# A change to a kernel

A Trainium2 kernel in raw Bass. Each change is traced through the code before it is run; then its result is given, and at the end why.

## The inputs

From the reference program:

~~~python
kernel_name = 'mk_lm_tower_d4_tok_ids1024_r4_df70fe'
~~~

The reference program's inputs, by name, type and shape:

~~~text
x: int32 [4, 512]
L0_tok_embeddings: float32 [8000, 256]
L0_attn_Wq: float32 [256, 256]
L0_attn_Wk: float32 [64, 256]
L0_attn_Wv: float32 [64, 256]
L0_attn_Wo: float32 [256, 256]
L0_attn_q_gamma: float32 [64]
L0_attn_k_gamma: float32 [64]
L0_ffn_norm1_w: float32 [256]
L0_ffn_w1: float32 [1024, 256]
L0_ffn_act_scale: float32 [1]
L0_ffn_act_bias: float32 [1]
L0_ffn_norm2_w: float32 [1024]
L0_ffn_w2: float32 [256, 1024]
L1_attn_Wq1: float32 [256, 256]
L1_attn_Wq2: float32 [256, 256]
L1_attn_Wk1: float32 [256, 256]
L1_attn_Wk2: float32 [256, 256]
L1_attn_Wv: float32 [256, 512]
L1_attn_Wc: float32 [512, 256]
L1_attn_lq1: float32 [16, 16]
L1_attn_lk1: float32 [16, 16]
L1_attn_lq2: float32 [16, 16]
L1_attn_lk2: float32 [16, 16]
L1_ffn_w_gate: float32 [768, 256]
L1_ffn_w_up: float32 [768, 256]
L1_ffn_w_down: float32 [256, 768]
L2_attn_Wq: float32 [256, 512]
L2_attn_Wkv: float32 [256, 1024]
L2_attn_Wo: float32 [512, 256]
L2_attn_bo: float32 [256]
L2_attn_rel_emb: float32 [32, 8]
L2_ffn_w_gate: float32 [704, 256]
L2_ffn_w_up: float32 [704, 256]
L2_ffn_w_down: float32 [256, 704]
L3_attn_Wq: float32 [256, 256]
L3_attn_bq: float32 [256]
L3_attn_Wk: float32 [256, 256]
L3_attn_bk: float32 [256]
L3_attn_Wv: float32 [256, 256]
L3_attn_bv: float32 [256]
L3_attn_Wo: float32 [256, 256]
L3_attn_bo: float32 [256]
L3_ffn_W_fc: float32 [1024, 256]
L3_ffn_ln_w: float32 [1024]
L3_ffn_ln_b: float32 [1024]
L3_ffn_W_proj: float32 [256, 1024]
~~~

## The kernel

This version passes the check below. Parts that the changes do not touch are left out, as marked.

~~~python
from contextlib import ExitStack
import numpy as np
import concourse.bass as bass
from concourse import mybir
F32 = mybir.dt.float32
BF16 = mybir.dt.bfloat16
I32 = mybir.dt.int32
ALU = mybir.AluOpType
ACT = mybir.ActivationFunctionType
AX = mybir.AxisListType
RMAX = bass.bass_isa.ReduceOp.max
RADD = bass.bass_isa.ReduceOp.add
P = 128
BATCH = 4
SEQ = 512
TOK = BATCH * SEQ
D = 256
KT = D // P
TPB = SEQ // P
NT = TOK // P
VOCAB = 8000
NEG = -1e30
MAGIC = 1.5 * 2.0 ** 23
LN_EPS = 1e-5
class Chain:
    def __init__(self, eng, sem, base=0):
        self.eng, self.sem, self.base, self.n = eng, sem, base, 0
# ... lines 28 to 34 left out
    def sb(self, name, shape, dt=F32):
        return self.stack.enter_context(self.nc.sbuf_tensor(f"{self.tag}_{name}", shape, dt))
    def ps(self, name, shape, dt=F32):
        return self.stack.enter_context(self.nc.psum_tensor(f"{self.tag}_{name}", shape, dt))
    used = []
    def sem(self, name):
        sem = self.stack.enter_context(self.nc.semaphore(f"{self.tag}_{name}"))
        Space.used.append(sem.num)
        return sem
# ... lines 44 to 57 left out
def bcast(ap, axis, shape):
    return ap.unsqueeze(axis).to_broadcast(shape)
# ... lines 60 to 69 left out
class Norm:
# ... lines 71 to 73 left out
        self.half = s.sb("ln_half", [P, NT])
# ... lines 75 to 82 left out
    def moments(self, dve, n=0, parts=1):
        c = Chain(dve, self.chain, n * NORM_STEPS)
        one = slice(n * NT // parts, (n + 1) * NT // parts)
        st, mean, half, var = self.stats[:, one], self.mean[:, one], self.half[:, one], self.var[:, one]
# ... lines 87 to 104 left out
def project_heads(nc, tag, h, ident, ones, stats, v_all, q_dram, k_dram, w, kind, stacks=None):
    with ExitStack() as stack:
# ... lines 107 to 133 left out
        elif rope:
            cos = weight("cos", w["cos"], [P, SEQ])
            sin = weight("sin", w["sin"], [P, SEQ])
            bias = weight("bias", w["bias"], [P, 4])
# ... lines 138 to 173 left out
        with nc.Block() as block:
# ... lines 175 to 203 left out
            def _(dve):
# ... lines 205 to 236 left out
                def norm_rotate(b):
# ... lines 238 to 247 left out
                    cc = bcast(cos[:], 2, [P, TPB, 5, 32])
                    sn = bcast(sin[:], 2, [P, TPB, 5, 32])
# ... lines 250 to 260 left out
                def body(b, last):
                    if not last:
                        normalise(b + 1, False)
                    if rope:
                        n = rotate(b)
                        assert n == ROPE_STEPS, n
                    if norm_rope:
                        n = norm_rotate(b)
                        assert n == NORM_ROPE_STEPS, n
# ... lines 270 to 293 left out
            def _(act):
# ... lines 295 to 307 left out
                def body(b, last):
# ... lines 309 to 326 left out
                    if rope:
                        for f, (_, scale, _, _, bs) in enumerate(mats):
# ... lines 329 to 331 left out
                            act.activation(raw[:, f, :], f_ps[:, f, :], ACT.Identity,
                                           bias=bs).then_inc(raw_ready, 1)
# ... lines 334 to 418 left out
class Stacks:
    ROWS, GU, RING = 96, 8, 4
# ... lines 421 to 440 left out
def attend_flow(nc, tag, h, ident, ident_bf, masks, stats, v_all, stacks, m_dram, w, a):
# ... lines 442 to 447 left out
    GU, RING, LEAD = Stacks.GU, Stacks.RING, 6
# ... lines 449 to 453 left out
    CU = 2 * CL
# ... lines 455 to 459 left out
    OFF = (0, 512, 896, 1152)
# ... lines 461 to 465 left out
    with ExitStack() as stack:
# ... lines 467 to 469 left out
        top = s.sb("top", [P, 2, GU * TPB])
        m_parts = s.sb("m_parts", [GU * TPB, 2, 2, P], BF16)
        o_t = s.sb("o_t", [P, SEQ])
        inv = s.sb("inv", [P, CU, TPB])
# ... lines 474 to 482 left out
        if maps == 2:
            both = s.sb("both", [P, CU, TPB, dv])
# ... lines 485 to 543 left out
        with nc.Block() as block:
# ... lines 545 to 563 left out
            def _(pool):
# ... lines 565 to 574 left out
                for p in range(NP):
                    row = pt[:, p % NB].rearrange("p u (k q) -> p u k q", q=P)
                    for half, diagonal in enumerate((slice(0, 5, 4), slice(7, 10, 2))):
                        for u in range(2):
                            tiles = row[:, u, diagonal, :]
                            pool.wait_ge(exped, 6 * p + 3 + 2 * half + u)
# ... lines 581 to 583 left out
            def _(pe):
# ... lines 585 to 599 left out
                def score(t, step):
# ... lines 601 to 604 left out
                    for u in range(2):
                        at = g % RING, stacks.slot(pl, u)
                        for k, (qb, lo, hi) in enumerate(TILES[step]):
                            ins = pe.matmul(s_ps[:, slot + u, lo:hi], qs[0:ROWS, at[0], at[1], qb * P:(qb + 1) * P],
                                            ks[0:ROWS, at[0], at[1], 0:hi - lo], start=(k == 0), stop=table_mask,
                                            skip_group_check=True)
                    if not table_mask:
                        for u in range(2):
                            lo, hi = ((256, 384), (128, 384), (384, 512))[step]
                            ins = pe.matmul(s_ps[:, slot + u, lo:hi].rearrange("p (a q) -> p a q", q=P), ident_bf[:],
                                            bcast(masks[:, 0, :], 1, [P, (hi - lo) // P, P]), start=False, stop=True,
                                            skip_group_check=True)
                    ins.then_inc(scored, 1)
                def turn_maxima(t):
# ... lines 619 to 621 left out
                    pe.transpose(s_ps[0:GU * TPB, slot, 384:512], top[:, g % 2, :], ident[:]).then_inc(m_turned, 1)
                def turned_scores(p, i):
# ... lines 624 to 629 left out
                    for kb in ((0,), (1,), (2, 3))[i // 2]:
                        lo = 256 if kb == 3 else 0
                        ins = pe.matmul(st_ps[:, n % 3, lo:lo + (TPB - kb) * P],
# ... lines 633 to 636 left out
                def weigh(c, half):
                    pe.wait_ge(blank if c == 0 else finished, max(1, c))
                    for kb in (2 * half, 2 * half + 1):
# ... lines 640 to 648 left out
                    if half == 1:
# ... lines 650 to 706 left out
            def _(act):
# ... lines 708 to 712 left out
                def exponent(p, i):
# ... lines 714 to 717 left out
                    lo, hi = ((0, 512), (512, 896), (896, 1280))[i // 2]
                    act.activation(pt[:, p % NB, i % 2, lo:hi], st_ps[:, n % 3, 0:hi - lo], ACT.Exp).then_inc(exped, 1)
# ... lines 720 to 753 left out
            def _(dve):
# ... lines 755 to 757 left out
                if maps == 2:
# ... lines 759 to 762 left out
                    dve.tensor_reduce(lam_sum[:], lam_prod[:], AX.X, ALU.add).then_inc(lam_ready, 1)
# ... lines 764 to 767 left out
                def maximum(t, step):
# ... lines 769 to 774 left out
                    col = top[:, g % 2, :].rearrange("p (u q) -> p u q", q=TPB)[:, places, :]
                    for qb, lo, hi in TILES[step]:
                        if table_mask:
                            for u in range(2):
                                ins = dve.tensor_tensor_reduce(
                                    out=trash[:, slot // 2, u, lo:hi], in0=s_ps[:, slot + u, lo:hi],
                                    in1=causal[:, SEQ - (hi - lo):SEQ], scale=-1.0, scalar=3e38, op0=ALU.add,
                                    op1=ALU.min, accum_out=col[:, u, qb:qb + 1])
                        else:
                            ins = dve.tensor_reduce(col[:, :, qb], s_ps[:, slot:slot + 2, lo:hi], AX.X, ALU.max,
# ... lines 785 to 796 left out
                def finish(c):
# ... lines 798 to 805 left out
                    k(dve.reciprocal(inv[:], acc[:, :, :, E - 1]))
                    weight = bcast(inv[:], 3, [P, CU, TPB, dv])
                    first = c % CB * CU * dv // maps
                    if maps == 2:
                        head = first // dv
                        second = inv[:].rearrange("p (i m) q -> p i m q", m=2)[:, :, 1, :]
                        k(dve.tensor_tensor(second, second, bcast(lam_less[:, head:head + CL], 2, [P, CL, TPB]),
                                            ALU.mult))
                        k(dve.tensor_tensor(both[:], acc[:, :, :, 0:dv], weight, ALU.mult))
                        each = both[:].rearrange("p (i m) q e -> p i m q e", m=2)
# ... lines 816 to 820 left out
                def last_column(b, k):
                    y = o[:, b % 2, :, CHUNK * dv * k:CHUNK * dv * (k + 1)].rearrange("p q (h e) -> p q h e", e=dv)
                    dve.wait_ge(finished, (PB * b + CHUNK * (k + 1)) // CL)
                    dve.tensor_reduce(y[:, :, :, dv - 1], y[:, :, :, 0:dv - 1], AX.X, ALU.add,
                                      negate=True).then_inc(centred, 1)
                def variance(b, k):
# ... lines 827 to 830 left out
                    g_steps(dve.tensor_reduce(g_var[:, :, hs], g_sq[:], AX.X, ALU.add))
                    dve.tensor_scalar(g_var[:, :, hs], g_var[:, :, hs], 1.0 / dv, LN_EPS, ALU.mult,
                                      ALU.add).then_inc(var_ready, 1)
                def reciprocal_root(b):
# ... lines 835 to 837 left out
                    g_steps(dve.reciprocal(g_rstd[:], g_std[:]))
                    g_steps(dve.tensor_scalar(g_rstd[:], g_rstd[:], 1.0 - w["lambda_init"], None, ALU.mult))
                def scale(i):
# ... lines 841 to 843 left out
                    dve.tensor_tensor(y, y, bcast(g_rstd[:, q, :], 2, [P, heads, dv]), ALU.mult).then_inc(scaled, 1)
# ... lines 845 to 963 left out
def attend_rows(nc, tag, h, ident, stats, v_all, q_all, k_all, table, w, a):
# ... lines 965 to 978 left out
    OFF = [sum(NK[:qb]) for qb in range(TPB)]
    AT = [P * sum(len(r) for r in rows[:kb]) for kb in range(TPB)]
    WIDE = sum(NK)
    SPAN = table.shape[2]
# ... lines 983 to 996 left out
    with ExitStack() as stack:
        s = Space(nc, stack, tag)
        probs = s.sb("probs", [P, 4, WIDE])
        top = s.sb("top", [P, 2, 2, TPB])
        sums = s.sb("sums", [P, 4, 2, TPB])
        pt = s.sb("pt", [P, 2, 2, WIDE])
        inv = s.sb("inv", [P, 2, TPB, 2])
# ... lines 1004 to 1026 left out
        with nc.Block() as block:
# ... lines 1028 to 1032 left out
            def _(pool):
# ... lines 1034 to 1045 left out
                for p in range(NP):
# ... lines 1047 to 1049 left out
                    pool.tensor_copy(wide[:, p % 2], bcast(inv[:, p % 2], 3, [P, TPB, 2, dv])).then_inc(widened, 1)
            @block.tensor
            def _(pe):
                def score(p, k):
# ... lines 1054 to 1057 left out
                    half = slice(u * d, (u + 1) * d)
                    for qb in STEPS[k // 2]:
                        ins = pe.matmul(s_ps[:, n % 4, at:at + NK[qb]], q_all[half, p, qb * P:(qb + 1) * P],
                                        k_all[half, p // PB if shared else p,
# ... lines 1062 to 1071 left out
                def turn(p, k):
# ... lines 1073 to 1077 left out
                    for kb in GROUPS[k % NS]:
                        for qb in rows[kb]:
                            lo = OFF[qb] + (kb - keys[qb][0]) * P
                            ins = pe.transpose(t_ps[:, slot, at:at + P], probs[:, (2 * p + u) % 4, lo:lo + P], ident[:])
# ... lines 1082 to 1130 left out
            def _(act):
                def exponent(p, k):
# ... lines 1133 to 1136 left out
                    for qb in STEPS[k // 2]:
                        row = probs[:, (2 * p + u) % 4, OFF[qb]:OFF[qb] + NK[qb]]
                        act.activation(row, row, ACT.Exp, bias=top[:, p % 2, u, qb:qb + 1], scale=-1.0,
# ... lines 1140 to 1164 left out
            def _(dve):
                def add(p, k):
# ... lines 1167 to 1174 left out
                    for qb in STEPS[k // 2]:
                        head = 0 if table.shape[1] == 1 else p % PB * 2 + u
                        ins = dve.tensor_tensor_reduce(
                            out=probs[:, (2 * p + u) % 4, OFF[qb]:OFF[qb] + NK[qb]], in0=s_ps[:, n % 4, at:at + NK[qb]],
                            in1=table[:, head, SPAN - NK[qb]:SPAN], scale=-1.0, scalar=LARGE, op0=ALU.add, op1=ALU.min,
                            accum_out=top[:, p % 2, u, qb:qb + 1])
# ... lines 1181 to 1191 left out
                def invert(p):
# ... lines 1193 to 1195 left out
                    dve.reciprocal(inv[:, p % 2].rearrange("p q u -> p u q"), sums[:, p % 4]).then_inc(inverted, 1)
# ... lines 1197 to 1228 left out
def front(nc, h, ident, ident_bf, ones, masks, stats, gathered, a, v_all, q_all, k_all, wq, wback):
    H = 1024
    with ExitStack() as stack:
        s = Space(nc, stack, "l0p")
        norm = Norm(s, stats)
        idx, row = s.sb("idx", [P, NT], I32), s.sb("row", [P, NT], I32)
# ... lines 1235 to 1249 left out
        junk, sums, wscale, magic = s.sb("junk", [P, 2 * H]), s.sb("sums", [P, 2]), s.sb("wscale", [P, 2]), s.sb("magic", [P, 1])
# ... lines 1251 to 1263 left out
        with nc.Block() as block:
# ... lines 1265 to 1291 left out
            def _(dve):
                c = Chain(dve, id_chain)
                dve.memset(ones[:], 1.0)
                dve.memset(magic[:], MAGIC)
# ... lines 1296 to 1305 left out
                for n, (angle, part) in enumerate(((cos, 0), (sin, 1), (sin, 0), (cos, 1))):
                    shape = [P, TPB, 5, 32]
                    dve.tensor_tensor(table[:, n], bcast(angle[:], 2, shape),
                                      bcast(gamma[:, :, part:64:2], 1, shape), ALU.mult).then_inc(tabled, 1)
# ... lines 1310 to 1320 left out
                def sums_of_squares(b):
# ... lines 1322 to 1324 left out
                    dve.tensor_reduce(ss[:, b % 2], sq[:, b % 2], AX.X, ALU.add).then_inc(chain, 1)
                    dve.wait_ge(chain, b + 1)
                    dve.tensor_scalar(ss[:, b % 2], ss[:, b % 2], 1.0 / 64, 1e-6, ALU.mult, ALU.add).then_inc(ss_ready, 1)
                def to_unit(b):
                    dve.wait_ge(root_ready, b + 1)
                    dve.reciprocal(rr[:, b % 2], ss_std[:, b % 2]).then_inc(unit, 1)
                    dve.wait_ge(unit, 2 * b + 1)
                    dve.tensor_tensor(raw[:, b % 2], raw[:, b % 2], bcast(rr[:, b % 2], 3, [P, TPB, 5, 64]),
# ... lines 1333 to 1351 left out
                def scale_weights():
# ... lines 1353 to 1355 left out
                    dve.reciprocal(wscale[:], wback[:]).then_inc(w_scaled, 1)
                def cut_weights(n):
                    dve.wait_ge(w_raised, n + 1)
                    dve.tensor_scalar(wf[n][:], wf[n][:], -MAGIC, 1.0, ALU.add, ALU.min).then_inc(w_cut, 1)
# ... lines 1360 to 1375 left out
            def _(act):
# ... lines 1377 to 1416 left out
                def raise_weights(n):
                    act.wait_ge(w_scaled, 2)
                    act.activation(wf[n][:], wf[n][:], ACT.Identity, bias=magic[:],
# ... lines 1420 to 1482 left out
def to_ternary(eng, c, wf, scale, out):
    c(eng.tensor_scalar(wf, wf, scale, MAGIC, ALU.mult, ALU.add))
    c(eng.tensor_scalar(wf, wf, -MAGIC, 1.0, ALU.add, ALU.min))
    return eng.tensor_scalar(out, wf, -1.0, None, ALU.max)
def ffn0(nc, h, ident_bf, stats, wq, wback, a):
    H = 1024
# ... lines 1489 to 1491 left out
    with ExitStack() as stack:
# ... lines 1493 to 1496 left out
        wpart, magic = s.sb("wpart", [P, 2]), s.sb("magic", [P, 1])
# ... lines 1498 to 1504 left out
        top, fac, hss, hstd, hrstd, y_scale = (s.sb("top", [P, 2]), s.sb("fac", [P, 2]), s.sb("hss", [P, 2]),
# ... lines 1506 to 1511 left out
        fac_ready, raised, xq_ready, x_turned, xt_ready = (s.sem("fac_ready"), s.sem("raised"), s.sem("xq_ready"),
                                                           s.sem("x_turned"), s.sem("xt_ready"))
        f_done, relu_ready, sq_ready, act_ready, ss_ready = (s.sem("f_done"), s.sem("relu_ready"), s.sem("sq_ready"),
                                                             s.sem("act_ready"), s.sem("ss_ready"))
        mean_ready, std_ready, weighed_ready, hq_ready = (s.sem("mean_ready"), s.sem("std_ready"),
                                                          s.sem("weighed_ready"), s.sem("hq_ready"))
        h_turned, ht_ready, y_done, added = s.sem("h_turned"), s.sem("ht_ready"), s.sem("y_done"), s.sem("added")
        with nc.Block() as block:
# ... lines 1520 to 1524 left out
            def _(dve):
                dve.memset(magic[:], MAGIC).then_inc(magic_set, 1)
# ... lines 1527 to 1533 left out
                c(dve.reciprocal(ms_rstd[:], ms_std[:]))
                c(dve.tensor_scalar(wpart[:], wback[:], 1.0 / 127, None, ALU.mult))
                dve.wait_ge(ready, 48)
                def front(r):
# ... lines 1538 to 1545 left out
                    c(dve.tensor_tensor(x, x, bcast(n1[:], 1, [P, 2, D]), ALU.mult))
                    c(dve.tensor_reduce(xtop[:], x, AX.X, ALU.max, apply_absolute_value=True))
# ... lines 1548 to 1552 left out
                    c(dve.reciprocal(xfac[:, r % 2], xtop[:]))
                    dve.scalar_tensor_tensor(out=xfac[:, r % 2], in0=xfac[:, r % 2], scalar=127.0, in1=rstd,
                                             op0=ALU.mult, op1=ALU.mult).then_inc(fac_ready, 1)
                def cut_x(r):
                    dve.wait_ge(raised, 2 * r + 2)
                    if r >= 1:
                        dve.wait_ge(x_turned, r)
                    dve.tensor_scalar(xq[:], xn[:, r % 2], -MAGIC, 127.0, ALU.add, ALU.min).then_inc(xq_ready, 1)
                def weigh(r):
                    c = Chain(dve, back_chain, r * BACK)
                    dve.wait_ge(act_ready, r + 1)
                    if r >= 1:
                        dve.wait_ge(hq_ready, r)
                    dve.tensor_tensor(weighed[:], act_h[:, r % 2], bcast(n2[:], 1, [P, 2, H]),
                                      ALU.mult).then_inc(weighed_ready, 1)
                    dve.wait_ge(weighed_ready, r + 1)
                    c(dve.tensor_reduce(top[:], weighed[:], AX.X, ALU.max, apply_absolute_value=True))
# ... lines 1570 to 1572 left out
                def cut_h(r):
                    c = Chain(dve, back_chain, r * BACK + 1)
                    dve.wait_ge(std_ready, r + 1)
                    dve.reciprocal(hrstd[:], hstd[:])
                    c(dve.scalar_tensor_tensor(out=top[:], in0=hstd[:], scalar=1e-5, in1=top[:], op0=ALU.mult, op1=ALU.max))
                    c(dve.reciprocal(fac[:], top[:]))
                    dve.scalar_tensor_tensor(out=y_scale[:, r % 2], in0=top[:], scalar=wpart[:, 1:2], in1=hrstd[:],
                                             op0=ALU.mult, op1=ALU.mult)
                    c(dve.tensor_scalar(fac[:], fac[:], 127.0, None, ALU.mult))
                    for t in range(2):
                        ins = dve.tensor_scalar(weighed[:, t, :], weighed[:, t, :], fac[:, t:t + 1], MAGIC, ALU.mult,
                                                ALU.add)
                    c(ins)
                    if r >= 1:
                        dve.wait_ge(h_turned, r)
                    dve.tensor_scalar(hq[:], weighed[:], -MAGIC, 127.0, ALU.add, ALU.min).then_inc(hq_ready, 1)
# ... lines 1589 to 1613 left out
            def _(act):
# ... lines 1615 to 1619 left out
                def raise_x(r):
                    act.wait_ge(fac_ready, r + 1)
                    for t in range(2):
                        x = xn[:, r % 2, t, :]
                        act.activation(x, x, ACT.Identity, bias=magic[:], scale=xfac[:, r % 2, t:t + 1]).then_inc(raised, 1)
# ... lines 1625 to 1636 left out
                def affine_part(r):
# ... lines 1638 to 1640 left out
                    act.activation(act_h[:, r % 2], hidden[:], ACT.Identity, bias=affine[:, 1:2],
                                   scale=affine[:, 0:1]).then_inc(act_ready, 1)
                def mean_square(r):
                    act.wait_ge(act_ready, r + 1)
# ... lines 1645 to 1654 left out
                def turn_h(r):
                    act.wait_ge(h_turned, r + 1)
# ... lines 1657 to 1675 left out
            def _(pe):
# ... lines 1677 to 1695 left out
                def turn_h(r):
# ... lines 1697 to 1703 left out
                    ins.then_inc(h_turned, 1)
# ... lines 1705 to 1723 left out
def ffn1(nc, h, ident, stats, a, bias_dram, table):
    HID = 768
    IT = HID // P
    BLOCK = 32
    NW = 3
    FLAT = IT * D
# ... lines 1730 to 1735 left out
    with ExitStack() as stack:
# ... lines 1737 to 1752 left out
        tops = s.sb("tops", [P, 4, IT])
        top, alltop = s.sb("top", [P, 5]), s.sb("alltop", [P, 5])
        scale, inv, factor = s.sb("scale", [P, 5]), s.sb("inv", [P, 5]), s.sb("factor", [P, 3])
        magic, back = s.sb("magic", [P, 1]), s.sb("back", [P, 1])
# ... lines 1757 to 1773 left out
        X, GATE, UP, GATED, O = range(5)
        with nc.Block() as block:
# ... lines 1776 to 1787 left out
            def _(pool):
# ... lines 1789 to 1793 left out
                pool.memset(magic[:], MAGIC).then_inc(magic_set, 1)
                pool.memset(back[:], -MAGIC).then_inc(magic_set, 1)
                for n in range(5):
                    pool.wait_ge(topped, n + 1)
                    pool.partition_all_reduce(alltop[:, n:n + 1], top[:, n:n + 1], P, RMAX).then_inc(alltopped, 1)
            @block.vector
            def _(dve):
# ... lines 1801 to 1803 left out
                def cut_weights(n):
                    v = raw[n].rearrange("p (b e) -> p b e", e=BLOCK)
                    shape = [P, FLAT // BLOCK, BLOCK]
                    dve.wait_ge(loaded, 16 * NW)
                    w(dve.tensor_reduce(wtop[:], v, AX.X, ALU.max, apply_absolute_value=True))
                    w(dve.tensor_scalar(wtop[:], wtop[:], 1.0 / 7, 1e-12, ALU.mult, ALU.max))
                    w(dve.reciprocal(winv[:], wtop[:]))
                    w(dve.tensor_tensor(v, v, bcast(winv[:], 2, shape), ALU.mult))
                    w(dve.tensor_scalar(raw[n], raw[n], MAGIC, -MAGIC, ALU.add, ALU.add))
                    w(dve.tensor_scalar(raw[n], raw[n], 7.0, -8.0, ALU.min, ALU.max))
                    dve.tensor_tensor(v, v, bcast(wtop[:], 2, shape), ALU.mult).then_inc(w_cut, 1)
                    dve.wait_ge(w_cut, n + 1)
                def scales(n, unit=None):
# ... lines 1817 to 1821 left out
                    ins = dve.reciprocal(inv[:, one], scale[:, one])
                    if unit is not None:
                        c(ins)
                        ins = dve.tensor_scalar(inv[:, one], inv[:, one], unit, None, ALU.mult)
                    ins.then_inc(scaled, 1)
                    dve.wait_ge(scaled, n + 1)
                def gate_top(f):
                    dve.wait_ge(copied, 2 * f + 2)
                    return dve.tensor_reduce(tops[:, 0, f:f + 1], gate[:, f, :], AX.X, ALU.max,
                                             apply_absolute_value=True)
# ... lines 1832 to 1834 left out
                dve.tensor_reduce(top[:, X:X + 1], flat, AX.X, ALU.max, apply_absolute_value=True).then_inc(topped, 1)
                cut_weights(0)
                scales(X)
                for b in range(BATCH):
                    part = xn[:, b * TPB:(b + 1) * TPB, :]
                    c(dve.tensor_scalar(part, part, inv[:, X:X + 1], MAGIC, ALU.mult, ALU.add))
                    dve.tensor_scalar(part, part, -MAGIC, 32767.0, ALU.add, ALU.min).then_inc(xs_ready, 1)
# ... lines 1842 to 1848 left out
                dve.tensor_reduce(top[:, GATE:GATE + 1], tops[:, 0, :], AX.X, ALU.max).then_inc(topped, 1)
                scales(GATE)
                for f in range(IT):
                    g, sg = gate[:, f, :], sig[:, f % 2, :]
                    dve.wait_ge(copied, GROUPS + 2 * f + 2)
                    ins = dve.tensor_reduce(tops[:, 1, f:f + 1], up[:, f, :], AX.X, ALU.max, apply_absolute_value=True)
                    if f == IT - 1:
                        c(ins)
                        dve.tensor_reduce(top[:, UP:UP + 1], tops[:, 1, :], AX.X, ALU.max).then_inc(topped, 1)
# ... lines 1858 to 1864 left out
                    ins = dve.tensor_reduce(tops[:, 2, f:f + 1], g, AX.X, ALU.max, apply_absolute_value=True)
                c(ins)
                dve.tensor_reduce(top[:, GATED:GATED + 1], tops[:, 2, :], AX.X, ALU.max).then_inc(topped, 1)
                def cut_up(f):
                    dve.wait_ge(up_scaled, f + 1)
                    u = up[:, f, :]
                    dve.tensor_scalar(u, u, -MAGIC, None, ALU.add).then_inc(up_cut, 1)
# ... lines 1872 to 1875 left out
                for f in range(IT):
# ... lines 1877 to 1881 left out
                    dve.scalar_tensor_tensor(out=g, in0=g, scalar=-MAGIC, in1=up[:, f, :], op0=ALU.add,
                                             op1=ALU.mult).then_inc(multiplied, 1)
                    dve.wait_ge(multiplied, f + 1)
                    ins = dve.tensor_reduce(tops[:, 3, f:f + 1], g, AX.X, ALU.max, apply_absolute_value=True)
                c(ins)
                dve.tensor_reduce(top[:, O:O + 1], tops[:, 3, :], AX.X, ALU.max).then_inc(topped, 1)
                scales(O, factor[:, 0:1])
                def cut_o(n):
                    dve.wait_ge(o_scaled, n + 1)
                    dve.tensor_scalar(cut[n % AHEAD], cut[n % AHEAD], -MAGIC, None, ALU.add).then_inc(o_ready, 1)
# ... lines 1892 to 1907 left out
            def _(act):
# ... lines 1909 to 1924 left out
                def copy(m):
                    f, half = m // 2 % IT, m % 2
                    act.wait_ge(done, m + 1)
                    act.activation((gate if m < GROUPS else up)[:, f, 2 * half * SEQ:2 * (half + 1) * SEQ],
                                   f_ps[:, 2 * half:2 * half + 2, :].rearrange("p a t -> p (a t)"), ACT.Copy,
                                   scale=scale[:, X:X + 1]).then_inc(copied, 1)
# ... lines 1931 to 1942 left out
                for f in range(IT):
                    g = gate[:, f, :]
                    act.activation(g, g, ACT.Identity, bias=magic[:], scale=inv[:, GATE:GATE + 1]).then_inc(gate_scaled, 1)
                    copy(GROUPS + 2 * f + 1)
                    act.wait_ge(gate_scaled, f + 1)
                    act.activation(g, g, ACT.Identity, bias=back[:]).then_inc(gate_cut, 1)
# ... lines 1949 to 1954 left out
                def scale_up(f):
                    act.activation(up[:, f, :], up[:, f, :], ACT.Identity, bias=magic[:],
                                   scale=inv[:, UP:UP + 1]).then_inc(up_scaled, 1)
                def scale_again(f):
                    act.activation(gate[:, f, :], gate[:, f, :], ACT.Identity, bias=magic[:],
                                   scale=inv[:, GATED:GATED + 1]).then_inc(again_scaled, 1)
                def late_cut(f):
                    act.wait_ge(up_cut, f)
                    act.wait_ge(up_scaled, f + 1)
                    act.activation(up[:, f, :], up[:, f, :], ACT.Identity, bias=back[:]).then_inc(up_cut, 1)
# ... lines 1965 to 1976 left out
                for n in range(CHUNKS):
                    if n >= AHEAD:
                        act.wait_ge(y_done, 2 * (n - AHEAD) + 2)
                    act.activation(cut[n % AHEAD], gate[:, :, n * CHUNK:(n + 1) * CHUNK], ACT.Identity, bias=magic[:],
                                   scale=inv[:, O:O + 1]).then_inc(o_scaled, 1)
            @block.tensor
            def _(pe):
# ... lines 1984 to 1993 left out
                def turn_weights(n):
# ... lines 1995 to 1997 left out
                    width = D if n < 2 else HID
# ... lines 1999 to 2020 left out
                def product(m):
                    f, half = m // 2 % IT, m % 2
# ... lines 2023 to 2025 left out
                    for b in (2 * half, 2 * half + 1):
# ... lines 2027 to 2046 left out
                pe.wait_ge(w_copied, 9)
                for n in range(CHUNKS):
                    pe.wait_ge(o_ready, n + 1)
                    for t in range(2):
                        i = 2 * n + t
                        if i >= 4:
                            pe.wait_ge(added, i - 3)
                        for k in range(IT):
                            ins = pe.matmul(f_ps[:, i % 4, 0:D], cut[n % AHEAD][:, k, t * P:(t + 1) * P],
                                            w_down[:, k, :], start=(k == 0), stop=(k == IT - 1))
                        ins.then_inc(y_done, 1)
BELOW = 1.0 - 2.0 ** -22
EXPONENT = 0x7F800000
def cut_fp4(dve, c, x, blocks, top, inv, magic):
    shape = [x.shape[0], blocks, 16]
    v = x.rearrange("p (b e) -> p b e", e=16)
    c(dve.tensor_reduce(top, v, AX.X, ALU.max, apply_absolute_value=True))
    c(dve.tensor_scalar(top, top, 1.0 / 6, 1e-12, ALU.mult, ALU.max))
    c(dve.reciprocal(inv, top))
    c(dve.scalar_tensor_tensor(out=v, in0=v, scalar=BELOW, in1=bcast(inv, 2, shape), op0=ALU.mult, op1=ALU.mult))
    c(dve.tensor_scalar(magic.bitcast(I32), x.bitcast(I32), EXPONENT, None, ALU.bitwise_and))
    c(dve.tensor_scalar(magic, magic, 1.0, MAGIC / 2, ALU.max, ALU.mult))
# ... lines 2069 to 2075 stand in the diff
    LAST = HID - (IT - 1) * P
    BIG = 1536
    with ExitStack() as stack:
        s = Space(nc, stack, "f2")
        norm = Norm(s, stats)
        rg, ru, rd = s.sb("rg", [P, IT, D]), s.sb("ru", [P, IT, D]), s.sb("rd", [P, KT, HID])
        wg, wu, wd = s.sb("wg", [P, KT, HID]), s.sb("wu", [P, KT, HID]), s.sb("wd", [P, IT, D])
        top, inv, magic = s.sb("top", [P, BIG // 16]), s.sb("inv", [P, BIG // 16]), s.sb("magic", [P, BIG])
        less = s.sb("less", [P, NT])
        both = s.sb("both", [P, 2, HID + D])
        xt, act_g, ht = s.sb("xt", [P, KT, P]), s.sb("act_g", [P, HID]), s.sb("ht", [P, IT, P])
        g_ps, u_ps = s.ps("g_ps", [P, 2, SEQ]), s.ps("u_ps", [P, 2, SEQ])
        t_ps, x_ps, y_ps = s.ps("t_ps", [P, 2, SEQ]), s.ps("x_ps", [P, SEQ]), s.ps("y_ps", [P, SEQ])
# ... lines 2089 to 2094 stand in the diff
        SPANS = ((0, SEQ), (SEQ, HID))
        groups = []
        for src, dst in ((rg, wg), (ru, wu)):
            for k in range(KT):
                for o0, o1 in ((0, 4), (4, IT)):
                    blocks = [(src[:, o, k * P:(k + 1) * P] if o < IT - 1 else src[0:LAST, o, k * P:(k + 1) * P],
                               (o - o0) * P, P if o < IT - 1 else LAST, P) for o in range(o0, o1)]
                    groups.append((blocks, dst[:, k, o0 * P:min(o1 * P, HID)], P))
        for k in range(IT):
            rows = P if k < IT - 1 else LAST
            blocks = [(rd[:, o, k * P:k * P + rows], o * P, P, rows) for o in range(KT)]
            groups.append((blocks, wd[0:rows, k, :], rows))
        with nc.Block() as block:
            @block.sync
            def _(sp):
                sp.wait_ge(blank, 2)
                for t, n in ((rg, "L2_wgate"), (ru, "L2_wup")):
                    sp.dma_start(t[:, 0:IT - 1, :], a[n][0:(IT - 1) * P, :].rearrange(
                        "(o p) d -> p o d", p=P)).then_inc(ready, 16)
                    sp.dma_start(t[0:LAST, IT - 1, :], a[n][(IT - 1) * P:HID, :]).then_inc(ready, 16)
                sp.dma_start(rd[:], a["L2_wdown"].rearrange("(o p) d -> p o d", p=P)).then_inc(ready, 16)
            @block.gpsimd
# ... lines 2117 to 2122 stand in the diff
                dve.scalar_tensor_tensor(out=less[:], in0=norm.mean[:], scalar=-1.0, in1=norm.rstd[:], op0=ALU.mult,
                                         op1=ALU.mult).then_inc(less_ready, 1)
                dve.wait_ge(ready, 16 * 5)
                c = Chain(dve, w_chain)
                for n, t in enumerate((rg, ru, rd)):
                    x = t[:].rearrange("p a b -> p (a b)")
                    m = x.shape[1]
# ... lines 2130 to 2162 stand in the diff
            def _(act):
                norm.root(act)
                def normalise(i):
                    if i >= 2:
# ... lines 2167 to 2178 stand in the diff
                        act.activation(xt[:].rearrange("p k t -> p (k t)"), x_ps[:, 0:KT * P],
                                       ACT.Copy).then_inc(xt_ready, 1)
                    if i + 2 < NT:
                        normalise(i + 2)
                    if i >= 2:
                        act.wait_ge(h_turned, i - 1)
                        if i >= 3:
                            act.wait_ge(y_done, i - 2)
                        act.activation(ht[:, 0:4, :].rearrange("p k t -> p (k t)"), t_ps[:, 0, :], ACT.Copy)
                        act.activation(ht[:, 4, :], t_ps[:, 1, 0:P], ACT.Copy)
                        act.activation(ht[0:LAST, 5, :], t_ps[0:LAST, 1, P:2 * P], ACT.Copy).then_inc(ht_ready, 1)
                    if i < NT:
                        act.wait_ge(g_done, i + 1)
                        if i >= 1:
                            act.wait_ge(hid_made, i)
# ... lines 2194 to 2199 stand in the diff
                    pe.wait_ge(w_cut, min(g // 4, 2) + 1)
                    if g >= 2:
                        pe.wait_ge(w_copied, g - 1)
                    for src, at, cols, out_rows in blocks:
                        n = src.shape[0]
                        ins = pe.transpose(t_ps[0:out_rows, g % 2, at:at + cols], src, ident[0:n, 0:n])
                    ins.then_inc(w_turned, 1)
                pe.wait_ge(w_copied, len(groups))
                for i in range(NT + 2):
                    now = both[:, i % 2]
                    pe.wait_ge(cut_done, i + 1)
                    if i < NT:
                        if i >= 1:
                            pe.wait_ge(xt_ready, i)
                        for k in range(KT):
                            ins = pe.transpose(x_ps[:, k * P:(k + 1) * P], now[:, HID + k * P:HID + (k + 1) * P],
                                               ident[:])
                        ins.then_inc(x_turned, 1)
                    if i >= 2:
                        if i >= 3:
                            pe.wait_ge(ht_ready, i - 2)
                        for k in range(IT):
                            rows = P if k < IT - 1 else LAST
                            ins = pe.transpose(t_ps[0:rows, k // 4, (k % 4) * P:(k % 4 + 1) * P],
                                               now[:, k * P:k * P + rows], ident[:])
                        ins.then_inc(h_turned, 1)
                    if i < NT:
                        pe.wait_ge(xt_ready, i + 1)
                        for out, wm, free, done in ((g_ps, wg, act_ready, g_done), (u_ps, wu, hid_made, u_done)):
                            if i >= 1:
                                pe.wait_ge(free, i)
                            for lo, hi in SPANS:
                                for k in range(KT):
                                    ins = pe.matmul(out[:, lo // SEQ, 0:hi - lo], xt[:, k, :], wm[:, k, lo:hi],
# ... lines 2234 to 2244 left out
def ffn3(nc, h, ident, stats, a):
    H = 1024
    HT = H // P
    with ExitStack() as stack:
# ... lines 2249 to 2263 left out
        xn_ready, x_turned, xt_ready, f_done = (s.sem("xn_ready"), s.sem("x_turned"), s.sem("xt_ready"),
# ... lines 2265 to 2267 left out
        h_turned, y_done, added = s.sem("h_turned"), s.sem("y_done"), s.sem("added")
# ... lines 2269 to 2272 left out
        with nc.Block() as block:
# ... lines 2274 to 2284 left out
            def _(dve):
                norm.moments(dve)
                dve.wait_ge(ready, 16 * 3)
                for n, wf in enumerate((w1, w2)):
                    dve.tensor_reduce(sums[:, n:n + 1], wf[:], AX.XY, ALU.add,
                                      apply_absolute_value=True).then_inc(summed, 1)
# ... lines 2291 to 2293 left out
                c(dve.reciprocal(wscale[:], wscale[:]))
                assert c.n == SCALED, c.n
                to_ternary(dve, c, w1[:], wscale[:, 0:1], w1[:]).then_inc(cut_w, 1)
                def front(i):
                    dve.wait_ge(x_turned, i)
                    norm.tile(dve, xn[:], h, i).then_inc(xn_ready, 1)
                def middle(i):
# ... lines 2301 to 2308 left out
                    c(dve.reciprocal(rstd[:], std[:]))
                    dve.wait_ge(h_turned, 2 * i)
# ... lines 2311 to 2313 left out
                    assert c.n == BACK
                def weigh(i):
                    dve.wait_ge(h_turned, 2 * i + 2)
# ... lines 2317 to 2334 left out
            def _(act):
# ... lines 2336 to 2347 left out
                def weigh(i):
                    act.wait_ge(h_turned, 2 * i + 1)
                    for k in range(4):
                        act.activation(ht[:, k, :], h_ps[:, 0, k * P:(k + 1) * P], ACT.Identity,
                                       bias=ln[:, 1, k:k + 1], scale=ln[:, 0, k:k + 1]).then_inc(ht_act, 1)
# ... lines 2353 to 2364 left out
            def _(pe):
                def turn(i, first, mid, late):
                    if late:
# ... lines 2368 to 2370 left out
                        for half in range(2):
                            for k in range(4):
                                ins = pe.transpose(h_ps[:, half, k * P:(k + 1) * P],
                                                   normed[:, (4 * half + k) * P:(4 * half + k + 1) * P], ident[:])
                            ins.then_inc(h_turned, 1)
                    if first:
                        pe.wait_ge(xn_ready, i + 1)
# ... lines 2378 to 2400 left out
def program(nc, a, out):
    Space.used.clear()
    with ExitStack() as stack:
# ... lines 2404 to 2410 left out
        stats = stack.enter_context(nc.sbuf_tensor("row_stats", [P, NT, 6], F32))
# ... lines 2412 to 2456 left out
        attention("l3", "rope", 16, 16, [q], [k],
                  dict(mats=[(a["L3_wq"], 0.25, q), (a["L3_wk"], 1.0, k)], bias=a["L3_bqk"],
# ... lines 2459 to 2468 left out
def _tiles(w):
    k, m = w.shape
# ... lines 2471 to 2489 left out
def kernel(**inputs):
# ... lines 2491 to 2537 left out
    for name, x in arrays.items():
        x = np.ascontiguousarray(x)
        feed[f"in_{name}"] = x
        aps[name] = nc.dram_tensor(f"in_{name}", x.shape, mybir.dt.from_np(x.dtype), kind="ExternalInput").ap()
# ... lines 2542 to 2545 left out
~~~

## The check

Each version is built for the chip and then run in the instruction-level simulator with its race detector on. The run must end, and the outputs must be finite and agree with the reference within bounds. A version can fail by a data race, a semaphore race, a deadlock, NaN or inf, wrong values, a read of memory that it has not written, or a refusal by the build. The simulator fills memory that was never written with NaN and refuses most reads of bytes that still belong to an earlier tile.

## Change 1, to the kernel above

~~~diff
--- before.py
+++ after.py
@@ -2069,7 +2069,18 @@
     c(dve.tensor_tensor(x, x, magic, ALU.add))
     c(dve.tensor_tensor(x, x, magic, ALU.subtract))
     return dve.tensor_tensor(v, v, bcast(top, 2, shape), ALU.mult)
-CUT_STEPS = 8
+BINADES = 0x40800000
+ROUND_STEPS = 6
+def round_fp4(dve, c, x, blocks, top, inv, magic):
+    shape = [x.shape[0], blocks, 16]
+    v = x.rearrange("p (b e) -> p b e", e=16)
+    c(dve.tensor_reduce(top, v, AX.X, ALU.max, apply_absolute_value=True))
+    c(dve.tensor_scalar(top, top, 1.0 / 6, 1e-12, ALU.mult, ALU.max))
+    c(dve.reciprocal(inv, top))
+    c(dve.scalar_tensor_tensor(out=v, in0=v, scalar=BELOW, in1=bcast(inv, 2, shape), op0=ALU.mult, op1=ALU.mult))
+    c(dve.tensor_scalar(magic.bitcast(I32), x.bitcast(I32), BINADES, None, ALU.bitwise_and))
+    c(dve.scalar_tensor_tensor(out=x, in0=magic, scalar=MAGIC / 2, in1=x, op0=ALU.mult, op1=ALU.add))
+    return dve.scalar_tensor_tensor(out=x, in0=magic, scalar=-MAGIC / 2, in1=x, op0=ALU.mult, op1=ALU.add)
 def ffn2(nc, h, ident, stats, a):
     HID = 704
     IT = (HID + P - 1) // P
@@ -2089,6 +2100,8 @@
         ready, blank, w_chain, w_cut, w_turned, w_copied = (s.sem("loaded"), s.sem("blank"), s.sem("w_chain"),
                                                             s.sem("w_cut"), s.sem("w_turned"), s.sem("w_copied"))
         chain, cut_done, x_turned, xt_ready = s.sem("chain"), s.sem("cut_done"), s.sem("x_turned"), s.sem("xt_ready")
+        rounded, raised, half_set = s.sem("rounded"), s.sem("raised"), s.sem("half_set")
+        half, tops = s.sb("half", [P, 1]), s.sb("tops", [P, 2, (HID + D) // 16])
         less_ready, xn_ready, g_done, u_done = s.sem("less_ready"), s.sem("xn_ready"), s.sem("g_done"), s.sem("u_done")
         act_ready, hid_made, h_turned = s.sem("act_ready"), s.sem("hid_made"), s.sem("h_turned")
         ht_ready, y_done, added = s.sem("ht_ready"), s.sem("y_done"), s.sem("added")
@@ -2117,6 +2130,7 @@
             def _(pool):
                 for t in (rg, ru):
                     pool.memset(t[:, IT - 1, :], 0.0).then_inc(blank, 1)
+                pool.memset(half[:], MAGIC / 2).then_inc(half_set, 1)
             @block.vector
             def _(dve):
                 norm.moments(dve)
@@ -2130,33 +2144,42 @@
                     cut_fp4(dve, c, x, m // 16, top[:, 0:m // 16], inv[:, 0:m // 16], magic[:, 0:m]).then_inc(w_cut, 1)
                     dve.wait_ge(w_cut, n + 1)
                 c = Chain(dve, chain)
+                def multiply(i):
+                    dve.wait_ge(act_ready, i - 1)
+                    dve.wait_ge(u_done, i - 1)
+                    if i >= 4:
+                        dve.wait_ge(h_turned, i - 3)
+                    for lo, hi in SPANS:
+                        ins = dve.tensor_tensor(both[:, i % 2, lo:hi], act_g[:, lo:hi], u_ps[:, lo // SEQ, 0:hi - lo],
+                                                ALU.mult)
+                    ins.then_inc(hid_made, 1)
                 for i in range(NT + 4):
                     now = both[:, i % 2]
                     if i >= 4:
                         dve.wait_ge(y_done, i - 3)
                         dve.tensor_tensor(h[:, i - 4, :], h[:, i - 4, :], y_ps[:, 0:D], ALU.add).then_inc(added, 1)
+                    lo, hi = 0 if i >= 2 else HID, HID + D if i < NT else HID
+                    n = hi - lo
+                    if i < NT + 2:
+                        if i < NT:
+                            dve.wait_ge(xn_ready, i + 1)
+                        if i >= 2:
+                            dve.wait_ge(hid_made, i - 1)
+                        if i >= 2:
+                            dve.wait_ge(cut_done, i - 1)
+                        round_fp4(dve, c, now[:, lo:hi], n // 16, tops[:, i % 2, 0:n // 16], inv[:, 0:n // 16],
+                                  magic[:, 0:n]).then_inc(rounded, 1)
+                        assert c.n == ROUND_STEPS * (i + 1), c.n
+                    if 1 <= i < NT + 1:
+                        multiply(i + 1)
                     if i >= 5:
                         dve.wait_ge(added, i - 4)
                         collect(dve, stats, h, i - 5)
-                    if 0 <= i - 2 < NT:
-                        dve.wait_ge(act_ready, i - 1)
-                        dve.wait_ge(u_done, i - 1)
-                        if i >= 4:
-                            dve.wait_ge(h_turned, i - 3)
-                        for lo, hi in SPANS:
-                            ins = dve.tensor_tensor(now[:, lo:hi], act_g[:, lo:hi], u_ps[:, lo // SEQ, 0:hi - lo],
-                                                    ALU.mult)
-                        ins.then_inc(hid_made, 1)
-                        dve.wait_ge(hid_made, i - 1)
                     if i < NT + 2:
-                        if i < NT:
-                            dve.wait_ge(xn_ready, i + 1)
-                        lo, hi = 0 if i >= 2 else HID, HID + D if i < NT else HID
-                        n = hi - lo
-                        cut_fp4(dve, c, now[:, lo:hi], n // 16, top[:, 0:n // 16], inv[:, 0:n // 16],
-                                magic[:, 0:n]).then_inc(cut_done, 1)
-                        dve.wait_ge(cut_done, i + 1)
-                        assert c.n == CUT_STEPS * (i + 1), c.n
+                        dve.wait_ge(raised, i + 1)
+                        v = now[:, lo:hi].rearrange("p (b e) -> p b e", e=16)
+                        dve.scalar_tensor_tensor(out=v, in0=v, scalar=-MAGIC / 2, in1=bcast(tops[:, i % 2, 0:n // 16], 2,
+                                                 [P, n // 16, 16]), op0=ALU.add, op1=ALU.mult).then_inc(cut_done, 1)
                 dve.wait_ge(added, NT)
                 collect(dve, stats, h, NT - 1)
             @block.scalar
@@ -2167,12 +2190,19 @@
                         act.wait_ge(x_turned, i - 1)
                     act.activation(both[:, i % 2, HID:HID + D], h[:, i, :], ACT.Identity, bias=less[:, i:i + 1],
                                    scale=norm.rstd[:, i:i + 1]).then_inc(xn_ready, 1)
+                def lift(i):
+                    lo, hi = 0 if i >= 2 else HID, HID + D if i < NT else HID
+                    act.wait_ge(rounded, i + 1)
+                    act.activation(both[:, i % 2, lo:hi], both[:, i % 2, lo:hi], ACT.Identity,
+                                   bias=half[:]).then_inc(raised, 1)
                 act.wait_ge(less_ready, 1)
                 normalise(0)
                 normalise(1)
                 for g, (blocks, dst, rows) in enumerate(groups):
                     act.wait_ge(w_turned, g + 1)
                     act.activation(dst, t_ps[0:rows, g % 2, 0:dst.shape[1]], ACT.Copy).then_inc(w_copied, 1)
+                act.wait_ge(half_set, 1)
+                lift(0)
                 for i in range(NT + 2):
                     if i < NT:
                         act.wait_ge(x_turned, i + 1)
@@ -2194,6 +2224,8 @@
                         for lo, hi in SPANS:
                             ins = act.activation(act_g[:, lo:hi], g_ps[:, lo // SEQ, 0:hi - lo], ACT.Silu)
                         ins.then_inc(act_ready, 1)
+                    if i + 1 < NT + 2:
+                        lift(i + 1)
             @block.tensor
             def _(pe):
                 for g, (blocks, dst, rows) in enumerate(groups):
~~~

### Trace

1. Hunks in order.
 - Module level: `CUT_STEPS` goes; `BINADES`, `ROUND_STEPS = 6` and `round_fp4` come in (buffers `x`, `top`, `inv`, `magic`).
 - Allocations: semaphores `rounded`, `raised`, `half_set`; tiles `half` [128,1] and `tops` [128,2,60].
 - Pool: a memset of `half`, incrementing `half_set`.
 - Vector: `multiply(i)` is a function called one trip early; the cut becomes `round_fp4`, a wait on `raised`, and a final `scalar_tensor_tensor` incrementing `cut_done`.
 - Scalar: `lift(i)` adds `half` in place; `lift(0)` comes before the loop, `lift(i + 1)` at each trip's end.

2. Arithmetic. The scaled value stays below about 6. The old code used binade max 1, times MAGIC/2 = 1.5·2^22, giving steps of 0.5 below 2, 1 in [2,4) and 2 in [4,8). With `BINADES` = 0x40800000, exponent 128 (0x40000000) gives 2.0 and exponent 129 gives 4.0. Exponent 127 gives 0x00800000 = 2^-126, and 126 gives 0. Lower exponents give one of the last two. The sign is masked off.
 For [2,4), 2·MAGIC/2 = 1.5·2^23, spacing 1. For [4,8), 1.5·2^24, spacing 2. The product is exact, so one rounding remains, as before. Below 2 the added term is 0 or 1.5·2^-104, which only alters values that later round to zero. Negative inputs keep the sum in the same binade.

3. Does the Scalar addition spoil 2, 3, 4 or 6? Adding 1.5·2^22 has spacing 0.5, so those integers survive, and values below 2 are rounded to 0.5 as formerly. The Trainium skill's ScalarE page gives scale and bias as a single-rounding fp32 FMA; Identity with a MAGIC bias is used the same way in `raise_x`. The final instruction subtracts exactly and multiplies by `tops`, which holds the scale. The values equal the old ones.

4. Operands. The mask goes through `tensor_scalar` on I32 bitcasts; 0x40800000 takes the place of 0x7F800000 as a raw pattern. The new `scalar_tensor_tensor` instructions have SBUF fp32 inputs on all 128 partitions, same start quadrant, equal shapes [128,n]. The final one has [128,n/16,16] for `v` and the broadcast. For n = 256, 704, 960 the block counts are 16, 44, 60, and `tops` has 60 columns. Growth is 484 bytes; `ffn2`'s own tiles sum to roughly 57 KB.

5. Step count: reduce, tensor_scalar, reciprocal, scale, mask and add are six `c(...)` calls, and the last is returned bare. `c.n == ROUND_STEPS * (i + 1)` gives 6, 12, ..., 108. No printed line outside the replaced assert uses `CUT_STEPS`; left-out lines cannot be checked.

6. Python scope: does `for lo, hi in SPANS` inside `multiply` clobber the outer `lo, hi` needed by `v = now[:, lo:hi]`? It is inside a nested def, so the names are local, and `i` is a parameter.

7. Start. ACT runs `normalise(0)` and `normalise(1)`, copies the groups, waits `half_set` 1, then `lift(0)` waits `rounded` 1. DVE trip 0: after the weights, `xn_ready` 1, round on `both[0,704:960]`, `rounded` 1, wait `raised` 1, final, `cut_done` 1. PE trip 0 turns x. ACT trip 0 copies xt, runs `normalise(2)` and Silu (`act_ready` 1), then `lift(1)` waits `rounded` 2. DVE trip 1: `xn_ready` 2, round, `rounded` 2, `multiply(2)` waits `act_ready` 1 and `u_done` 1, both from product 0. Then `raised` 2 comes from `lift(1)`. No cycle.

8. Middle trip i = 7. DVE first waits `y_done` 4, the same value at the same trip as before. Round waits `xn_ready` 8 (normalise(7), ACT trip 5), `hid_made` 6 (`multiply(7)`, DVE trip 6) and `cut_done` 6. `multiply(8)` waits `act_ready` 7 (ACT trip 6), `u_done` 7 (PE trip 6, needing `cut_done` 7 and `hid_made` 6) and `h_turned` 5 (PE trip 6). `raised` 8 is `lift(7)`, end of ACT trip 6, which needs `rounded` 8, already issued before the multiply. ACT trip 6 asks `hid_made` 6 before Silu, given in DVE trip 6. The y product's lines are left out; the waits on it by ACT and DVE keep their values, and `added` keeps its place at the head of the trip.

9. End, NT = 16. DVE trip 16 rounds 0:704 after `hid_made` 15, and `multiply(17)` waits 16, 16 and `h_turned` 14. Trip 17 waits `hid_made` 16 and skips the multiply. Lifts run for 0 to 17, so `raised` reaches 18. `hid_made` ends at 16. Trips 18 and 19 only add and collect.

10. Could `multiply(i+1)` overwrite `both[(i+1)%2,0:704]` while still in use from trip i-1? PE's transpose in trip i-1 brings `h_turned` to i-2, and the wait inside is (i+1)-3 = i-2, active from i = 3. For i = 1, 2 PE has turned no hidden rows. The final of trip i-1 precedes `cut_done` i, which PE waited for before the product signalled by `u_done` i.

11. Removed waits: DVE on `hid_made` straight after the multiply, and on `cut_done` after the cut. The DVE page warns that neither queue order nor DRAIN makes a read-after-write safe. The multiply is next read by round(i+1), behind `hid_made` i. `tops[i%2]` is rewritten by round(i) against the read of final(i-2), behind `cut_done` i-1. `inv` readers are closed by the chain. `magic`'s last reader signals `rounded` i, which `lift(i-1)` waits for before the `raised` i awaited by DVE. The first `magic` and `inv` writes follow `w_cut` 3.

12. ACT against DVE on `both[i%2]`: `lift(i)` follows `rounded`, final(i) follows `raised`. `normalise(i+2)` waits `x_turned` i+1, behind PE's wait on `cut_done` i+1, so it follows both. Concurrent `lift(i)` and `multiply(i+1)` use opposite slots.

13. PSUM: PE writes `u_ps` for product i only after `hid_made` i, that is after `multiply(i+1)`; `g_ps` after `act_ready` i. `multiply` reads only after `u_done`. `act_g` is rewritten after `hid_made` i. No bank meets two engines.

14. Semaphores: `rounded` has only DVE increments, `raised` only ACT, `half_set` only Pool. Three more are added to `ffn2`'s list; the whole kernel's total cannot be formed from the printed lines. `half` is written before `act.wait_ge(half_set, 1)` lets `lift(0)` read it.

15. Weighing. No fault was found. The riskiest new access is the early write by `multiply(i+1)` into the slot PE transposed one trip before, closed by `dve.wait_ge(h_turned, i - 3)` and by `u_done`. Remaining risk lies in left-out uses of `CUT_STEPS` and in the unprinted y product. The forecast is that the version should pass.

Verdict before the run: it passes the check (chance of passing: 88 in 100).

### Result

The version passed the check. It also gave the right result on a Trainium2 chip.

## Why change 1 passed

A near version failed with a data race:

~~~text
RaceCondition: Single-core race (core 0)
WRITE(f2_top) without proper synchronization with prior op READ(f2_top) which is DVE instruction #1768, but this WRITE is only synchronized with DVE instructions through #1767.
Prior Instruction I-12865 : DVE TensorScalarPtr wait:S[f2_raised]>=1 out=[dt.float32@f2_both_set+704:[[1920, 128], [1, 256]]] in=[dt.float32@f2_both_set+704:[[1920, 128], [1, 256]], -6291456, dt.float32@f2_top_set:[[96, 128], [1, 16], [0, 16]]] op0=AluOpType.add reverse0=False op1=AluOpType.mult reverse1=False apply_transpose=False is_tensor_scalar_addr=False is_scalar_tensor_tensor=True is_tensor_tensor_scan=False negate_second_output=False  update:S[f2_cut_done]++1
[cut]
~~~

From that version to this one:

~~~diff
--- before.py
+++ after.py
@@ -2102,5 +2102,5 @@
         chain, cut_done, x_turned, xt_ready = s.sem("chain"), s.sem("cut_done"), s.sem("x_turned"), s.sem("xt_ready")
         rounded, raised, half_set = s.sem("rounded"), s.sem("raised"), s.sem("half_set")
-        half = s.sb("half", [P, 1])
+        half, tops = s.sb("half", [P, 1]), s.sb("tops", [P, 2, (HID + D) // 16])
         less_ready, xn_ready, g_done, u_done = s.sem("less_ready"), s.sem("xn_ready"), s.sem("g_done"), s.sem("u_done")
         act_ready, hid_made, h_turned = s.sem("act_ready"), s.sem("hid_made"), s.sem("h_turned")
@@ -2166,5 +2166,7 @@
                         if i >= 2:
                             dve.wait_ge(hid_made, i - 1)
-                        round_fp4(dve, c, now[:, lo:hi], n // 16, top[:, 0:n // 16], inv[:, 0:n // 16],
+                        if i >= 2:
+                            dve.wait_ge(cut_done, i - 1)
+                        round_fp4(dve, c, now[:, lo:hi], n // 16, tops[:, i % 2, 0:n // 16], inv[:, 0:n // 16],
                                   magic[:, 0:n]).then_inc(rounded, 1)
                         assert c.n == ROUND_STEPS * (i + 1), c.n
@@ -2177,5 +2179,5 @@
                         dve.wait_ge(raised, i + 1)
                         v = now[:, lo:hi].rearrange("p (b e) -> p b e", e=16)
-                        dve.scalar_tensor_tensor(out=v, in0=v, scalar=-MAGIC / 2, in1=bcast(top[:, 0:n // 16], 2,
+                        dve.scalar_tensor_tensor(out=v, in0=v, scalar=-MAGIC / 2, in1=bcast(tops[:, i % 2, 0:n // 16], 2,
                                                  [P, n // 16, 16]), op0=ALU.add, op1=ALU.mult).then_inc(cut_done, 1)
                 dve.wait_ge(added, NT)
~~~

The place most easily broken is the block-scale buffer. The final `scalar_tensor_tensor` reads the scale, and a later `round_fp4` rewrites it with its `tensor_reduce`. Before the change, `dve.wait_ge(cut_done, i + 1)` after each cut kept the two apart; the change removes it.

Now trip i uses `tops[:, i % 2, ...]`, so trip 1 writes the other half. From trip 2, `dve.wait_ge(cut_done, i - 1)` proves that the final of trip i-2, the last reader of that half, has ended: trip 2 waits for 1, trip 17 for 16.

The near version had one `top` and no such wait. Its message names `READ(f2_top)` by DVE instruction #1768, I-12865, which waits `S[f2_raised]>=1`, works on 256 columns from +704 and updates `f2_cut_done`: the final of trip 0. The later write is likely the `tensor_reduce` of trip 1; the print does not name it. Waiting for `raised` orders the round before the final, but says nothing of the final's own end.

The rule comes from the message: between two DVE compute instructions, as here, an earlier read must be synchronized before the write. The Vector page's measurements cover read-after-write, not this order. The near version on a chip: not run.

The trace in hindsight. The forecast was right. Step 11 decided it: it lists the removed waits and closes the `tops` rewrite against the final of trip i-2 by `cut_done` i-1. Step 15 picks the early write by `multiply(i+1)` as the riskiest access, while the near run failed on the scale buffer; step 11 had already closed that. Steps 8 and 13 rest partly on left-out lines for the y product and `y_ps`, step 5 on unprinted uses of `CUT_STEPS`, step 14 on an unformed semaphore total. The build and the passing run settle these for this version.

When a completion wait after an in-place step is dropped so that work can overlap, list every small scratch operand that step still reads, and find for each the wait or explicit drain that holds back its next write on the same engine, also where a second slot puts that write off.
